# A change to a kernel

A Trainium2 kernel in raw Bass for eight cores. Each change is traced through the code before it is run; then its result is given, and at the end why.

## The inputs

From the reference program:

~~~python
kernel_name = 'mk_dlrm_tower_d1_rec_r8_51d1a9'
~~~

The reference program's inputs, by name, type and shape, before any split over the cores:

~~~text
dense_ctx: float32 [512, 16]
ids: int32 [512, 8]
tbl_0: float32 [1250, 1024]
tbl_1: float32 [1250, 1024]
tbl_2: float32 [1250, 1024]
tbl_3: float32 [1250, 1024]
tbl_4: float32 [12500, 1024]
tbl_5: float32 [1250, 1024]
tbl_6: float32 [1250, 1024]
tbl_7: float32 [1250, 1024]
W_top1: float32 [1040, 512]
b_top1: float32 [512]
W_top2: float32 [512, 256]
b_top2: float32 [256]
W_top3: float32 [256, 1]
L0_rec_Wn1: float32 [1024, 1024]
L0_rec_bn1: float32 [1024]
L0_rec_Wn2: float32 [1024, 1024]
L0_rec_bn2: float32 [1024]
L0_rec_Wa1: float32 [2048, 1024]
L0_rec_ba1: float32 [1024]
L0_rec_Wa2: float32 [1024, 1024]
L0_rec_ba2: float32 [1024]
L0_rec_Wo1: float32 [2048, 1024]
L0_rec_bo1: float32 [1024]
L0_rec_Wo2: float32 [1024, 1024]
L0_rec_bo2: float32 [1024]
L0_rec_not_idx: int32 [2]
L0_rec_and_pairs: int32 [2, 2]
L0_rec_or_pairs: int32 [1, 2]
~~~

## The kernel

This version passes the check below.

~~~python
from contextlib import ExitStack
import concourse.bass as bass
from concourse import mybir
ALU = mybir.AluOpType
ACT = mybir.ActivationFunctionType
AX = mybir.AxisListType
F32 = mybir.dt.float32
F32R = mybir.dt.float32r
I32 = mybir.dt.int32
CORES = 8
P = 128
R = 512 // CORES
H = 1024
KT = H // P
KH = KT // 2
NF = 8
NPAIR = 6
NG = NF // 2
NE = NF + 2
D1, D2, DC = 512, 256, 16
BANK = 512
SQ = 32
HALVES = ((0, KH), (KH, KH))
A2_PARTS = ((0, KH), (4, 2), (6, 2))
QUARTERS = ((0, KH), (KT, KH), (KH, KH), (KT + KH, KH))
def by_rows(layer, parts):
    return [(layer, k, n, c, BANK) for k, n in parts for c in (0, BANK)]
UNITS = (by_rows("n1", HALVES) + by_rows("n2", HALVES) + by_rows("a1", QUARTERS) + by_rows("o1", QUARTERS)
         + by_rows("a2", A2_PARTS)
         + [("o2", k, 2, 0, BANK) for k in (0, 2, 4, 6)]
         + [("o2", 0, KH, BANK, BANK // 2), ("o2", KH, KH, BANK, BANK // 2)]
         + [("t1", 0, 2, 0, D1), ("t1", 2, 2, 0, D1)]
         + [("o2", k, n, BANK + BANK // 2, BANK // 2) for k, n in ((0, 4), (4, 2), (6, 2))]
         + [("t1", 4, 2, 0, D1), ("t1", 6, 1, 0, D1), ("t1", 7, 1, 0, D1), ("t2", 0, 2, 0, D2), ("t2", 2, 2, 0, D2)])
N_UNIT = len(UNITS)
FIRST = {name: [v[0] for v in UNITS].index(name) for name in ("n1", "n2", "a1", "o1", "a2", "o2", "t1", "t2")}
U_N1, U_N2, U_A1, U_O1, U_A2, U_O2, U_T1, U_T2 = FIRST.values()
SPLIT = [u for u in range(N_UNIT) if UNITS[u][0] not in ("t1", "t2")]
U_Z = (U_O2 + 3, U_O2 + 5, SPLIT[-1])
Z_PARTS = ((0, 4), (4, 2), (6, 2))
UNIT = KHUNIT = KH * BANK
RAW_COLUMNS = 9 * UNIT
HI_COLUMNS = 4 * UNIT
IN_FLIGHT = 16
TOP_AT = 20
def split_no(u):
    return SPLIT.index(u)
def unit_columns(u):
    return UNITS[u][2] * UNITS[u][4]
def ring_places(units, columns):
    at, after, head = {}, {}, 0
    for u in units:
        n = unit_columns(u)
        if head + n > columns:
            head = 0
        at[u] = head
        after[u] = max([v + 1 for v in at if v != u and at[v] < head + n and head < at[v] + unit_columns(v)], default=0)
        head += n
    return at, after
RAW_AT, RAW_AFTER = ring_places(range(N_UNIT), RAW_COLUMNS)
HI_AT, HI_AFTER = ring_places(SPLIT, HI_COLUMNS)
B_N1, B_N2, B_A1, B_O1, B_A2, B_O2 = range(6)
SEL_N1, SEL_N2, SEL_A1, SEL_O1, SEL_Z = range(5)
N_SEL = 5
N_BIAS = 6
EK = 2 * N_BIAS
X_W = H
X_TIMES = X_W
X_LESS = X_TIMES + 2 * N_SEL
X_COLS = X_LESS + 1
TOP_K = DC + 1
T_1, T_2, T_IN = 0, D1, D1 + D2
T_COLS = T_IN + R
I_IDS = 0
I_OFFS = I_IDS + NG
I_FIELD = I_OFFS + NG
I_MINE = I_FIELD + NF
I_COLS = I_MINE + 1
C_IDENT, C_SUM = 0, P
C_FIELD_NO = C_SUM + R
C_SECOND = C_FIELD_NO + NF
C_W3 = C_SECOND + 1
C_COLS = C_W3 + D2 // P
WARM_UP = 36
def program(nc, table, ints, consts, extras, top, stream, out):
    V = table.shape[0]
    with ExitStack() as ctx:
        used = [(nc.sbuf_base + 63) // 64 * 64]
        def place(name, shape, dt, at=None):
            size = 4
            for n in shape[1:]:
                size *= n
            if at is None:
                at = used[0]
                used[0] += (size + 31) // 32 * 32
            return nc.alloc_sbuf_tensor_at(name, shape, dt, offset=at)
        def area(size):
            at = used[0]
            used[0] += size
            return at
        at_ring = area(RAW_COLUMNS * 4)
        w_raw = place("w_raw", [P, RAW_COLUMNS], F32, at_ring)
        w_lo = place("w_lo", [P, RAW_COLUMNS], F32R, at_ring)
        w_hi = place("w_hi", [P, HI_COLUMNS], F32R)
        at_x, at_hid = area(2 * H * 4), area(2 * H * 4)
        x = place("x", [P, 2, KT, P], F32R, at_x)
        hid = place("hid", [P, 2, KT, P], F32R, at_hid)
        and1 = [place("and_first", [P, 2, KT, P], F32R, at_x), place("and_second", [P, 2, KT, P], F32R, at_hid)]
        at_rows = [area(H * 4) for _ in range(NG)]
        e_rows = [place(f"e_rows{g}", [P, H], F32, at_rows[g]) for g in range(NG)]
        rest = e_rows[0]
        or1 = place("or1", [P, 2, KT, 2, R], F32R)
        entries = place("entries", [P, KT, NE, R], F32)
        rows_a = place("rows_a", [P, H], F32)
        rows_b = place("rows_b", [P, H], F32, at_rows[2])
        t_rows = place("t_rows", [P, H], F32)
        at_st = area(3 * KT * 2 * R * 4)
        and2 = place("and2", [P, KT, 2, R], F32R, at_st)
        or2 = place("or2", [P, KT, 2, R], F32R, at_st + KT * 2 * R * 4)
        z = place("z", [P, KT, R], F32, at_st + 2 * KT * 2 * R * 4)
        extras_raw = place("extras_raw", [EK, X_COLS], F32, at_st)
        top_sb = place("top_sb", [TOP_K, T_COLS], F32)
        h1 = place("h1", [P, D1 // P, R], F32)
        h2 = place("h2", [P, D2 // P, R], F32)
        ex_hi = place("ex_hi", [EK, X_W], F32R)
        ex = place("ex", [EK, X_W], F32R)
        sel = place("sel", [EK, N_SEL, P], F32R)
        con = place("con", [P, C_COLS], F32)
        y_row = place("y_row", [1, R], F32)
        ints_i = place("ints_i", [P, I_COLS], I32)
        ints_f = place("ints_f", [P, I_COLS], F32)
        e_idx = place("e_idx", [P, NG], I32)
        slot_n0 = place("slot_n0", [P, NPAIR], F32)
        slot_n1 = place("slot_n1", [P, NPAIR], F32)
        slot_in = place("slot_in", [P, NPAIR], F32)
        slot_up = place("slot_up", [P, NPAIR], F32)
        slot_add = place("slot_add", [P, NPAIR], F32)
        slot_no = place("slot_no", [P, NPAIR], F32)
        slot_entry = place("slot_entry", [P, NPAIR], I32)
        slot_is = place("slot_is", [P, NPAIR, NF], F32)
        is_n0 = place("is_n0", [P, NF], F32)
        is_n1 = place("is_n1", [P, NF], F32)
        in_not = place("in_not", [P, NF], F32)
        paired = place("paired", [P, NF], F32)
        unpaired = place("unpaired", [P, NF], F32)
        n_paired = place("n_paired", [P, 1], F32)
        count = place("count", [P, 1], F32)
        inv_count = place("inv_count", [P, 1], F32)
        used_up = place("used_up", [P, NF], F32)
        alone = place("alone", [P, NF], F32)
        w_rest = place("w_rest", [P, NG], F32)
        is_mine = place("is_mine", [P, NF], F32)
        t_pick = place("t_pick", [P, NF], F32)
        t_sum = place("t_sum", [P, 1], F32)
        same = place("same", [P, 1], F32)
        again = place("again", [P, 1], F32)
        t_once = place("t_once", [P, 1], F32)
        w_t = place("w_t", [P, 1], F32)
        nc.sbuf_tensor("fence", [P, used[0] - nc.sbuf_base], mybir.dt.uint8).__enter__()
        acc = [ctx.enter_context(nc.psum_tensor(f"acc{i}", [P, H], F32)) for i in range(2)]
        tps = [ctx.enter_context(nc.psum_tensor(f"tps{i}", [P, KT, P], F32)) for i in range(2)]
        def halved(h):
            return slice(h * KH, (h + 1) * KH)
        sums = [[t[:, h * KH:h * KH + KH // 2, :].rearrange("p k (j b) -> p (k j) b", j=2) for h in range(2)] for t in tps]
        h1_ps = [tps[1][:, f // 2 * KH, f % 2 * R:f % 2 * R + R] for f in range(D1 // P)]
        z_ps = [acc[0][:, 0:BANK], acc[0][:, BANK:BANK + BANK // 2], acc[1][:, 0:BANK // 2]]
        z_tps = [tps[0][:, 0:2, :].rearrange("p k (j b) -> p (k j) b", j=2), tps[0][:, KH, :].rearrange("p (k b) -> p k b", k=2),
                 tps[0][:, 2, :].rearrange("p (k b) -> p k b", k=2)]
        h2_ps = [acc[1][:, BANK + f * R:BANK + f * R + R] for f in range(D2 // P)]
        y_ps = acc[1][0:1, BANK + P:BANK + P + R]
        ident = con[:, C_IDENT:C_IDENT + P]
        half_sum = con[:, C_SUM:C_SUM + R]
        field_no = con[:, C_FIELD_NO:C_FIELD_NO + NF]
        pair_fields = ints_f[:, I_FIELD + 2:I_FIELD + NF]
        n0, n1 = ints_f[:, I_FIELD:I_FIELD + 1], ints_f[:, I_FIELD + 1:I_FIELD + 2]
        def sem(name):
            return ctx.enter_context(nc.semaphore(name))
        ints_in, consts_in, top_in = sem("ints_in"), sem("consts_in"), sem("top_in")
        extras_in = sem("extras_in")
        raw_in = [sem(f"raw_in{i}") for i in range(IN_FLIGHT)]
        hi_set, lo_set, unit_used = sem("hi_set"), sem("lo_set"), sem("unit_used")
        extras_hi, extras_lo = sem("extras_hi"), sem("extras_lo")
        prep, idx_set, entry_set = sem("prep"), sem("idx_set"), sem("entry_set")
        rows_in = [sem(f"rows_in{g}") for g in range(NG)]
        rest_weights, rest_added = sem("rest_weights"), sem("rest_added")
        emb_tp, emb_set, emb_late = sem("emb_tp"), [sem("emb_set0"), sem("emb_set1")], sem("emb_late")
        x_hi, x_lo = sem("x_hi"), sem("x_lo")
        n1_rows, hid_tp, hid_hi, hid_lo = sem("n1_rows"), sem("hid_tp"), sem("hid_hi"), sem("hid_lo")
        n2_rows, t_tp, t_set = sem("n2_rows"), sem("t_tp"), [sem("t_set0"), sem("t_set1")]
        slot_hi, slot_lo = sem("slot_hi"), sem("slot_lo")
        a1_rows, and_tp, and_hi, and_lo = sem("a1_rows"), sem("and_tp"), sem("and_hi"), sem("and_lo")
        o1_rows, or_tp, or_hi, or_lo = sem("o1_rows"), sem("or_tp"), sem("or_hi"), sem("or_lo")
        z_rows, z_tp, z_set = sem("z_rows"), sem("z_tp"), sem("z_set")
        h1_done, h1_set, h2_done, h2_set = sem("h1_done"), sem("h1_set"), sem("h2_done"), sem("h2_set")
        y_done, y_set, stored = sem("y_done"), sem("y_set"), sem("stored")
        HI, LO = 0, 1
        block = ctx.enter_context(nc.Block())
        @block.sync
        def _(sp):
            sp.dma_start(ints_i[:], ints).then_inc(ints_in, 16)
            at = 0
            for u in range(N_UNIT):
                n = unit_columns(u)
                if u in (1, 2):
                    sp.wait_ge(rows_in[u - 1], 16)
                after = max(RAW_AFTER[u], u - IN_FLIGHT + 1)
                if after > 0:
                    sp.wait_ge(unit_used, after)
                sp.dma_start(w_raw[:, RAW_AT[u]:RAW_AT[u] + n],
                             stream[at:at + P * n].rearrange("(p c) -> p c", p=P)).then_inc(raw_in[u % IN_FLIGHT], 16)
                at += P * n
                if u == TOP_AT:
                    sp.dma_start(top_sb[:], top).then_inc(top_in, 16)
            sp.wait_ge(stored, 16)
        @block.gpsimd
        def _(pool):
            pool.wait_ge(idx_set, 1)
            for g in range(NG):
                pool.indirect_dma_start(e_rows[g][:], None, table, bass.IndirectOffsetOnAxis(ap=e_idx[:, g:g + 1], axis=0),
                                        bounds_check=V - 1, oob_is_err=False).then_inc(rows_in[g], 16)
        @block.tensor
        def _(pe):
            def bank(a, b):
                return acc[a][:, b * BANK:(b + 1) * BANK]
            def part_of(x, part, k0):
                return lambda i: x[:, part, k0 + i, :]
            def both_of(x, k0):
                return lambda i: x[:, k0 + i].rearrange("p j b -> p (j b)")
            def hi_pass(u, dst, x_of, stop=False):
                pe.wait_ge(hi_set, split_no(u) + 1)
                _, _, tiles, _, n = UNITS[u]
                for i in range(tiles):
                    ins = pe.matmul(dst, x_of(i), w_hi[:, HI_AT[u] + i * n:HI_AT[u] + (i + 1) * n], start=False, stop=stop and i == tiles - 1)
                return ins
            def lo_pass(u, dst, x_of, stop=False):
                pe.wait_ge(lo_set, split_no(u) + 1)
                _, _, tiles, _, n = UNITS[u]
                for i in range(tiles):
                    ins = pe.matmul(dst, x_of(i), w_lo[:, RAW_AT[u] + i * n:RAW_AT[u] + (i + 1) * n], start=False, stop=stop and i == tiles - 1)
                return ins
            def bias(dst, n, b, kind, start=True):
                pe.matmul(dst, sel[:, kind, :], ex[:, b * BANK:b * BANK + n], start=start, stop=False)
            def transposes(tp, rows, h, done):
                for k in range(h * KH, (h + 1) * KH):
                    ins = pe.transpose(tp[:, k, :], rows[:, k * P:(k + 1) * P], ident)
                ins.then_inc(done, 1)
            def summed_transposes(dst, rows, done):
                for k in range(KH):
                    ins = pe.matmul(dst[:, k, :], rows[:, k * P:(k + 1) * P], half_sum, start=True, stop=True)
                ins.then_inc(done, 1)
            def busy(n):
                for _ in range(n):
                    pe.transpose(tps[1][:, KT - 1, :], ident, ident)
            pe.wait_ge(consts_in, 16)
            busy(WARM_UP)
            for g in range(NG):
                pe.wait_ge(rows_in[g], 16)
                for h in range(2):
                    if g >= 2:
                        pe.wait_ge(emb_set[h], g - 1)
                    transposes(tps[g % 2], e_rows[g], h, emb_tp)
            pe.wait_ge(extras_lo, 1)
            for b in range(2):
                bias(bank(0, b), BANK, b, SEL_N1)
                bias(bank(1, b), BANK, b, SEL_N2)
            for i in range(4):
                u, h, b = U_N1 + i, i // 2, i % 2
                pe.wait_ge(x_hi, 2 * h + 2)
                hi_pass(u, bank(0, b), part_of(x, HI, h * KH))
                lo_pass(u, bank(0, b), part_of(x, HI, h * KH))
                if i == 3:
                    pe.wait_ge(n1_rows, 1)
                    transposes(tps[0], rows_a, 0, hid_tp)
                pe.wait_ge(x_lo, 2 * h + 2)
                hi_pass(u, bank(0, b), part_of(x, LO, h * KH), h == 1).then_inc(unit_used, 1)
            for i in range(4):
                u, h, b = U_N2 + i, i // 2, i % 2
                pe.wait_ge(hid_hi, h + 1)
                hi_pass(u, bank(1, b), part_of(hid, HI, h * KH))
                lo_pass(u, bank(1, b), part_of(hid, HI, h * KH))
                if i == 0:
                    pe.wait_ge(n1_rows, 2)
                    transposes(tps[0], rows_a, 1, hid_tp)
                    for c in range(2):
                        bias(bank(0, c), BANK, c, SEL_A1)
                if i == 3:
                    pe.wait_ge(n2_rows, 1)
                    transposes(tps[1], t_rows, 0, t_tp)
                pe.wait_ge(hid_lo, h + 1)
                hi_pass(u, bank(1, b), part_of(hid, LO, h * KH), h == 1).then_inc(unit_used, 1)
            for i in range(8):
                u, q, b = U_A1 + i, i // 2, i % 2
                xs, k0 = and1[q % 2], q // 2 * KH
                pe.wait_ge(slot_hi, 2 * q + 2)
                hi_pass(u, bank(0, b), part_of(xs, HI, k0))
                lo_pass(u, bank(0, b), part_of(xs, HI, k0))
                if i == 0:
                    pe.wait_ge(n2_rows, 2)
                    transposes(tps[1], t_rows, 1, t_tp)
                pe.wait_ge(slot_lo, 2 * q + 2)
                hi_pass(u, bank(0, b), part_of(xs, LO, k0), q == 3).then_inc(unit_used, 1)
            for b in range(2):
                bias(bank(1, b), BANK, b, SEL_O1)
            for i in range(8):
                u, q, b = U_O1 + i, i // 2, i % 2
                pe.wait_ge(slot_hi, 9 + q % 2)
                pe.wait_ge(slot_lo, 9 + q % 2)
                xs = both_of(or1[:, q % 2], q // 2 * KH)
                hi_pass(u, bank(1, b), xs)
                lo_pass(u, bank(1, b), xs, q == 3).then_inc(unit_used, 1)
                if i in (1, 2):
                    pe.wait_ge(a1_rows, i)
                    summed_transposes(sums[0][i - 1], rows_a[:, (i - 1) * BANK:i * BANK], and_tp)
                if i == 3:
                    for c in range(2):
                        pe.matmul(z_ps[c], sel[:, SEL_Z, :], ex[:, c * BANK:c * BANK + (BANK, BANK // 2)[c]], start=True, stop=False)
                if i == 5:
                    pe.wait_ge(top_in, 16)
                    for h in range(2):
                        pe.wait_ge(t_set[h], 1)
                    for f in range(D1 // P):
                        pe.matmul(h1_ps[f], top_sb[:, T_1 + f * P:T_1 + (f + 1) * P], top_sb[:, T_IN:T_IN + R], start=f % 2 == 0, stop=False)
            for u in range(U_A2, U_O2):
                _, k0, tiles, c0, _ = UNITS[u]
                pe.wait_ge(and_hi, k0 // KH + 1)
                pe.wait_ge(and_lo, k0 // KH + 1)
                xs = both_of(and2, k0)
                if c0 == 0:
                    hi_pass(u, z_ps[0], xs)
                    lo_pass(u, z_ps[0], xs).then_inc(unit_used, 1)
                else:
                    if k0 == 0:
                        pe.wait_ge(o1_rows, 1)
                        pe.matmul(z_ps[2], sel[:, SEL_Z, :], ex[:, BANK + BANK // 2:H], start=True, stop=False)
                    pe.wait_ge(hi_set, split_no(u) + 1)
                    for i in range(2 * tiles):
                        at = HI_AT[u] + i * BANK // 2
                        pe.matmul(z_ps[1 + i % 2], xs(i // 2), w_hi[:, at:at + BANK // 2], start=False, stop=False)
                    pe.wait_ge(lo_set, split_no(u) + 1)
                    for i in range(2 * tiles):
                        at = RAW_AT[u] + i * BANK // 2
                        ins = pe.matmul(z_ps[1 + i % 2], xs(i // 2), w_lo[:, at:at + BANK // 2], start=False, stop=False)
                    ins.then_inc(unit_used, 1)
                if u in (U_A2 + 1, U_A2 + 2):
                    pe.wait_ge(and_lo, 2)
                    pe.wait_ge(o1_rows, u - U_A2)
                    summed_transposes(sums[0][u - U_A2 - 1], rows_b[:, (u - U_A2 - 1) * BANK:(u - U_A2) * BANK], or_tp)
            def o2_unit(u):
                _, k0, tiles, c0, n = UNITS[u]
                pe.wait_ge(or_hi, k0 // KH + 1)
                pe.wait_ge(or_lo, k0 // KH + 1)
                part = 0 if c0 < BANK else 1 if c0 == BANK else 2
                hi_pass(u, z_ps[part], both_of(or2, k0))
                lo_pass(u, z_ps[part], both_of(or2, k0), u in U_Z).then_inc(unit_used, 1)
            def t1_unit(u):
                _, k0, tiles, _, _ = UNITS[u]
                pe.wait_ge(raw_in[u % IN_FLIGHT], 16 * (u // IN_FLIGHT + 1))
                for k in range(k0, k0 + tiles):
                    for f in range(D1 // P):
                        at = (k - k0) * D1 + f * P
                        ins = pe.matmul(h1_ps[f], w_raw[:, RAW_AT[u] + at:RAW_AT[u] + at + P], z[:, k, :], start=False, stop=k == KT - 1 and f % 2 == 1)
                        if k == KT - 1 and f == 1:
                            ins.then_inc(h1_done, 1)
                return ins
            def z_transposes(part):
                k0, tiles = Z_PARTS[part]
                pe.wait_ge(z_rows, part + 1)
                for k in range(tiles):
                    ins = pe.matmul(z_tps[part][:, k, :], rows_a[:, (k0 + k) * P:(k0 + k + 1) * P], half_sum, start=True, stop=True)
                ins.then_inc(z_tp, 1)
            for u in range(U_O2, U_Z[1]):
                o2_unit(u)
            z_transposes(0)
            o2_unit(U_Z[1])
            for f in range(D2 // P):
                pe.matmul(h2_ps[f], top_sb[:, T_2 + f * P:T_2 + (f + 1) * P], top_sb[:, T_IN:T_IN + R], start=f == 0, stop=False)
            pe.wait_ge(z_set, 1)
            t1_unit(U_T1).then_inc(unit_used, 1)
            t1_unit(U_T1 + 1).then_inc(unit_used, 1)
            z_transposes(1)
            for u in range(U_T1 + 2, U_Z[2] + 1):
                o2_unit(u)
            pe.wait_ge(z_set, 2)
            t1_unit(U_Z[2] + 1).then_inc(unit_used, 1)
            z_transposes(2)
            pe.wait_ge(z_set, 3)
            t1_unit(U_T2 - 2).then_inc(unit_used, 1)
            t1_unit(U_T2 - 1).then_inc(h1_done, 1)
            for u in (U_T2, U_T2 + 1):
                pe.wait_ge(raw_in[u % IN_FLIGHT], 16 * (u // IN_FLIGHT + 1))
                pe.wait_ge(h1_set, u - U_T2 + 1)
                for i in range(2):
                    for f in range(D2 // P):
                        at = RAW_AT[u] + i * D2 + f * P
                        ins = pe.matmul(h2_ps[f], w_raw[:, at:at + P], h1[:, 2 * (u - U_T2) + i, :],
                                        start=False, stop=u == N_UNIT - 1 and i == 1 and f == D2 // P - 1)
            ins.then_inc(h2_done, 1)
            pe.wait_ge(h2_set, 1)
            for f in range(D2 // P):
                ins = pe.matmul(y_ps, con[:, C_W3 + f:C_W3 + f + 1], h2[:, f, :], start=f == 0, stop=f == D2 // P - 1)
            ins.then_inc(y_done, 1)
        @block.scalar
        def _(act):
            act.dma_start(con[:], consts).then_inc(consts_in, 16)
            act.dma_start(extras_raw[:], extras).then_inc(extras_in, 16)
            def weights_hi(u):
                act.wait_ge(raw_in[u % IN_FLIGHT], 16 * (u // IN_FLIGHT + 1))
                if HI_AFTER[u] > 0:
                    act.wait_ge(unit_used, HI_AFTER[u])
                n = unit_columns(u)
                act.copy(w_hi[:, HI_AT[u]:HI_AT[u] + n], w_raw[:, RAW_AT[u]:RAW_AT[u] + n]).then_inc(hi_set, 1)
            def read_out(rows, a, b, func, after, ready):
                cols = slice(b * BANK, (b + 1) * BANK)
                act.wait_ge(unit_used, after)
                act.activation(rows[:, cols], acc[a][:, cols], func).then_inc(ready, 1)
            def entry_hi(dst, entry, tiles, ready):
                act.copy(dst, entries[:, tiles, bass.ds(entry, 1), :]).then_inc(ready, 1)
            def halves_of(x):
                return x[:, HI].rearrange("p k (j b) -> p k j b", j=2)
            act.wait_ge(extras_in, 16)
            act.copy(ex_hi[:], extras_raw[:, 0:X_W])
            act.copy(sel[:].rearrange("p s (j b) -> p (s j) b", j=2),
                     extras_raw[:, X_TIMES:X_LESS].unsqueeze(2).broadcast_to([EK, 2 * N_SEL, R])).then_inc(extras_hi, 1)
            weights_hi(0)
            act.wait_ge(ints_in, 16)
            field = [act.value_load(ints_i[0:1, I_FIELD + j:I_FIELD + j + 1], min_val=0, max_val=NF - 1) for j in range(2)]
            act.wait_ge(entry_set, 1)
            slot = [act.value_load(slot_entry[0:1, s:s + 1], min_val=0, max_val=NE - 1) for s in range(NPAIR)]
            for g in range(NG):
                for h in range(2 if g < 2 else 1):
                    act.wait_ge(emb_tp, 2 * g + h + 1)
                    act.copy(entries[:, halved(h), 2 * g:2 * g + 2, :].rearrange("p k j b -> p k (j b)"),
                             tps[g % 2][:, halved(h), :]).then_inc(emb_set[h], 1)
                if g == 0:
                    act.wait_ge(rest_weights, 1)
                    act.activation(rest[:], rest[:], ACT.Copy, scale=w_rest[:, 0:1]).then_inc(rest_added, 1)
            for h in range(2):
                act.wait_ge(emb_set[h], (NG, 2)[h])
                if h == 1:
                    act.wait_ge(emb_late, 2)
                for j in range(2):
                    entry_hi(halves_of(x)[:, halved(h), j:j + 1, :], field[j], halved(h), x_hi)
                weights_hi(1 + h)
            weights_hi(3)
            weights_hi(4)
            read_out(rows_a, 0, 0, ACT.Relu, U_N1 + 3, n1_rows)
            weights_hi(5)
            act.wait_ge(hid_tp, 1)
            act.copy(hid[:, HI, halved(0), :], tps[0][:, halved(0), :]).then_inc(hid_hi, 1)
            read_out(rows_a, 0, 1, ACT.Relu, U_N1 + 4, n1_rows)
            weights_hi(6)
            weights_hi(7)
            act.wait_ge(hid_tp, 2)
            act.copy(hid[:, HI, halved(1), :], tps[0][:, halved(1), :]).then_inc(hid_hi, 1)
            weights_hi(8)
            weights_hi(9)
            read_out(t_rows, 1, 0, ACT.Tanh, U_N2 + 3, n2_rows)
            weights_hi(10)
            act.wait_ge(t_tp, 1)
            act.copy(entries[:, halved(0), NF:NE, :].rearrange("p k j b -> p k (j b)"), tps[1][:, halved(0), :]).then_inc(t_set[0], 1)
            act.wait_ge(t_set[0], 1)
            for j in range(2):
                entry_hi(halves_of(and1[0])[:, halved(0), j:j + 1, :], slot[2 * j], halved(0), slot_hi)
            read_out(t_rows, 1, 1, ACT.Tanh, U_N2 + 4, n2_rows)
            for j in range(2):
                entry_hi(halves_of(and1[1])[:, halved(0), j:j + 1, :], slot[2 * j + 1], halved(0), slot_hi)
            weights_hi(11)
            act.wait_ge(t_set[1], 1)
            for g in range(2):
                for j in range(2):
                    entry_hi(halves_of(and1[g])[:, halved(1), j:j + 1, :], slot[2 * j + g], halved(1), slot_hi)
                weights_hi(12 + g)
            for j in range(2):
                entry_hi(or1[:, j, :, HI:HI + 1, :], slot[4 + j], slice(0, KT), slot_hi)
                weights_hi(14 + j)
            weights_hi(16)
            weights_hi(17)
            for b in range(2):
                read_out(rows_a, 0, b, ACT.Relu, U_A1 + 7 + b, a1_rows)
                weights_hi(18 + b)
            weights_hi(20)
            for h in range(2):
                act.wait_ge(and_tp, h + 1)
                act.copy(and2[:, halved(h), HI, :], sums[0][h]).then_inc(and_hi, 1)
                weights_hi(21 + h)
            for u in range(23, U_A2 + 2):
                weights_hi(u)
            for b in range(2):
                if b == 0:
                    act.wait_ge(rest_added, NG)
                read_out(rows_b, 1, b, ACT.Copy, U_O1 + 7 + b, o1_rows)
                weights_hi(U_A2 + 2 + b)
            weights_hi(U_A2 + 4)
            for h in range(2):
                act.wait_ge(or_tp, h + 1)
                act.activation(or2[:, halved(h), HI, :], sums[0][h], ACT.Relu).then_inc(or_hi, 1)
                weights_hi(U_A2 + 5 + h)
            for u in range(U_O2 + 1, U_T1):
                weights_hi(u)
            def z_copy(part):
                k0, tiles = Z_PARTS[part]
                act.wait_ge(z_tp, part + 1)
                act.copy(z[:, k0:k0 + tiles, :], z_tps[part]).then_inc(z_set, 1)
            z_copy(0)
            for u in range(U_T1 + 2, U_Z[2] + 1):
                weights_hi(u)
            z_copy(1)
            z_copy(2)
            for h in range(2):
                act.wait_ge(h1_done, h + 1)
                act.activation(h1[:, 2 * h:2 * h + 2, :], tps[1][:, h * KH, :].rearrange("p (f b) -> p f b", f=2),
                               ACT.Relu).then_inc(h1_set, 1)
            act.wait_ge(h2_done, 1)
            act.activation(h2[:], acc[1][:, BANK:BANK + P].rearrange("p (f b) -> p f b", f=2), ACT.Relu).then_inc(h2_set, 1)
            act.wait_ge(y_done, 1)
            act.copy(y_row[:], y_ps).then_inc(y_set, 1)
            act.wait_ge(y_set, 1)
            act.dma_start(out.rearrange("b o -> o b"), y_row[:]).then_inc(stored, 16)
        @block.vector
        def _(dve):
            links = [0]
            def link(ins):
                links[0] += 1
                ins.then_inc(prep, 1)
                dve.wait_ge(prep, links[0])
            def weights_lo(u):
                dve.wait_ge(hi_set, split_no(u) + 1)
                n = unit_columns(u)
                dve.tensor_tensor(w_lo[:, RAW_AT[u]:RAW_AT[u] + n], w_raw[:, RAW_AT[u]:RAW_AT[u] + n], w_hi[:, HI_AT[u]:HI_AT[u] + n].bitcast(F32),
                                  ALU.subtract).then_inc(lo_set, 1)
            def entry_lo(dst, hi, entry, tiles, ready):
                dve.tensor_tensor(dst, entries[:, tiles, bass.ds(entry, 1), :], hi.bitcast(F32), ALU.subtract).then_inc(ready, 1)
            def halves_of(x, part):
                return x[:, part].rearrange("p k (j b) -> p k j b", j=2)
            def add_rest(n):
                dve.wait_ge(rest_added, n)
                if n < NG:
                    dve.wait_ge(rows_in[n], 16)
                else:
                    dve.wait_ge(n2_rows, 2)
                rows, w = (e_rows[n], w_rest[:, n:n + 1]) if n < NG else (t_rows, w_t)
                dve.scalar_tensor_tensor(out=rest[:], in0=rows[:], scalar=w[:, 0:1], in1=rest[:],
                                         op0=ALU.mult, op1=ALU.add).then_inc(rest_added, 1)
            dve.wait_ge(ints_in, 16)
            dve.tensor_tensor(e_idx[:], ints_i[:, I_IDS:I_IDS + NG], ints_i[:, I_OFFS:I_OFFS + NG], ALU.add).then_inc(idx_set, 1)
            link(dve.tensor_copy(ints_f[:], ints_i[:]))
            dve.tensor_scalar(slot_n0[:], pair_fields, n0, None, ALU.is_equal)
            dve.tensor_scalar(slot_up[:], pair_fields, -1.0, float(NE - 1), ALU.mult, ALU.add)
            link(dve.tensor_scalar(slot_n1[:], pair_fields, n1, None, ALU.is_equal))
            link(dve.tensor_tensor(slot_in[:], slot_n0[:], slot_n1[:], ALU.max))
            link(dve.tensor_tensor(slot_add[:], slot_in[:], slot_up[:], ALU.mult))
            link(dve.tensor_tensor(slot_add[:], slot_add[:], slot_n0[:], ALU.subtract))
            link(dve.tensor_tensor(slot_no[:], slot_add[:], pair_fields, ALU.add))
            dve.tensor_copy(slot_entry[:], slot_no[:]).then_inc(entry_set, 1)
            dve.wait_ge(consts_in, 16)
            dve.tensor_scalar(is_n0[:], field_no, n0, None, ALU.is_equal)
            dve.tensor_scalar(is_n1[:], field_no, n1, None, ALU.is_equal)
            dve.tensor_tensor(same[:], n0, n1, ALU.is_equal)
            dve.tensor_scalar(is_mine[:], field_no, ints_f[:, I_MINE:I_MINE + 1], None, ALU.is_equal)
            link(dve.tensor_tensor(slot_is[:], pair_fields.unsqueeze(2).broadcast_to([P, NPAIR, NF]),
                                   field_no.unsqueeze(1).broadcast_to([P, NPAIR, NF]), ALU.is_equal))
            dve.tensor_tensor(in_not[:], is_n0[:], is_n1[:], ALU.max)
            dve.scalar_tensor_tensor(out=again[:], in0=same[:], scalar=-1.0, in1=con[:, C_SECOND:C_SECOND + 1], op0=ALU.mult, op1=ALU.mult)
            link(dve.tensor_reduce(paired[:], slot_is[:].rearrange("p s f -> p f s"), AX.X, ALU.max))
            dve.tensor_scalar(unpaired[:], paired[:], -1.0, 1.0, ALU.mult, ALU.add)
            dve.tensor_tensor(used_up[:], paired[:], in_not[:], ALU.max)
            link(dve.tensor_reduce(n_paired[:], paired[:], AX.X, ALU.add))
            dve.tensor_tensor(t_pick[:], is_mine[:], unpaired[:], ALU.mult)
            link(dve.tensor_scalar(count[:], n_paired[:], -1.0, float(NF + NPAIR // 2), ALU.mult, ALU.add))
            dve.tensor_reduce(t_sum[:], t_pick[:], AX.X, ALU.add)
            link(dve.reciprocal(inv_count[:], count[:]))
            dve.scalar_tensor_tensor(out=t_once[:], in0=again[:], scalar=1.0, in1=inv_count[:], op0=ALU.add, op1=ALU.mult)
            link(dve.tensor_scalar(alone[:], used_up[:], 0.0, inv_count[:, 0:1], ALU.is_equal, ALU.mult))
            by_pair = alone[:].rearrange("p (g j) -> p g j", j=2)
            dve.tensor_tensor(w_t[:], t_sum[:], t_once[:], ALU.mult)
            dve.tensor_copy(w_rest[0:R, :], by_pair[0:R, :, 0])
            dve.tensor_copy(w_rest[R:P, :], by_pair[R:P, :, 1]).then_inc(rest_weights, 1)
            dve.wait_ge(rest_weights, 1)
            field = [dve.value_load(ints_i[0:1, I_FIELD + j:I_FIELD + j + 1], min_val=0, max_val=NF - 1) for j in range(2)]
            dve.wait_ge(entry_set, 1)
            slot = [dve.value_load(slot_entry[0:1, s:s + 1], min_val=0, max_val=NE - 1) for s in range(NPAIR)]
            dve.wait_ge(extras_hi, 1)
            dve.scalar_tensor_tensor(out=ex[:], in0=ex_hi[:].bitcast(F32), scalar=extras_raw[:, X_LESS:X_LESS + 1],
                                     in1=extras_raw[:, 0:X_W], op0=ALU.mult, op1=ALU.add).then_inc(extras_lo, 1)
            weights_lo(0)
            add_rest(1)
            for g in range(2, NG):
                dve.wait_ge(emb_tp, 2 * g + 2)
                dve.tensor_copy(entries[:, halved(1), 2 * g:2 * g + 2, :].rearrange("p k j b -> p k (j b)"),
                                tps[g % 2][:, halved(1), :]).then_inc(emb_late, 1)
                if g == 2:
                    add_rest(2)
            for h in range(2):
                dve.wait_ge(emb_set[h], (NG, 2)[h])
                if h == 1:
                    dve.wait_ge(emb_late, 2)
                for j in range(2):
                    dve.wait_ge(x_hi, 2 * h + j + 1)
                    entry_lo(halves_of(x, LO)[:, halved(h), j:j + 1, :], halves_of(x, HI)[:, halved(h), j:j + 1, :],
                             field[j], halved(h), x_lo)
                weights_lo(1 + h)
            weights_lo(3)
            add_rest(3)
            weights_lo(4)
            weights_lo(5)
            dve.wait_ge(hid_hi, 1)
            dve.tensor_tensor(hid[:, LO, halved(0), :], tps[0][:, halved(0), :], hid[:, HI, halved(0), :].bitcast(F32),
                              ALU.subtract).then_inc(hid_lo, 1)
            weights_lo(6)
            weights_lo(7)
            dve.wait_ge(hid_hi, 2)
            dve.tensor_tensor(hid[:, LO, halved(1), :], tps[0][:, halved(1), :], hid[:, HI, halved(1), :].bitcast(F32),
                              ALU.subtract).then_inc(hid_lo, 1)
            weights_lo(8)
            weights_lo(9)
            weights_lo(10)
            def and_lo_part(g, h):
                for j in range(2):
                    dve.wait_ge(slot_hi, 4 * h + 2 * g + j + 1)
                    entry_lo(halves_of(and1[g], LO)[:, halved(h), j:j + 1, :], halves_of(and1[g], HI)[:, halved(h), j:j + 1, :],
                             slot[2 * j + g], halved(h), slot_lo)
            and_lo_part(0, 0)
            and_lo_part(1, 0)
            dve.wait_ge(t_tp, 2)
            dve.tensor_copy(entries[:, halved(1), NF:NE, :].rearrange("p k j b -> p k (j b)"), tps[1][:, halved(1), :]).then_inc(t_set[1], 1)
            dve.wait_ge(t_set[1], 1)
            weights_lo(11)
            for g in range(2):
                and_lo_part(g, 1)
                weights_lo(12 + g)
            for j in range(2):
                dve.wait_ge(slot_hi, 9 + j)
                entry_lo(or1[:, j, :, LO:LO + 1, :], or1[:, j, :, HI:HI + 1, :], slot[4 + j], slice(0, KT), slot_lo)
                weights_lo(14 + j)
            for u in range(16, 20):
                weights_lo(u)
            weights_lo(20)
            for h in range(2):
                dve.wait_ge(and_hi, h + 1)
                dve.tensor_tensor(and2[:, halved(h), LO, :], sums[0][h], and2[:, halved(h), HI, :].bitcast(F32),
                                  ALU.subtract).then_inc(and_lo, 1)
                weights_lo(21 + h)
            add_rest(NG)
            for u in range(23, U_A2 + 5):
                weights_lo(u)
            for h in range(2):
                dve.wait_ge(or_hi, h + 1)
                dve.scalar_tensor_tensor(out=or2[:, halved(h), LO, :], in0=sums[0][h], scalar=0.0,
                                         in1=or2[:, halved(h), HI, :].bitcast(F32), op0=ALU.max, op1=ALU.subtract).then_inc(or_lo, 1)
                weights_lo(U_A2 + 5 + h)
            for u in range(U_O2 + 1, U_Z[1]):
                weights_lo(u)
            def z_read_out(part):
                k0, tiles = Z_PARTS[part]
                cols = slice(k0 * P, (k0 + tiles) * P)
                dve.wait_ge(unit_used, U_Z[part] + 1)
                dve.scalar_tensor_tensor(out=rows_a[:, cols], in0=z_ps[part], scalar=inv_count[:, 0:1], in1=rest[:, cols],
                                         op0=ALU.mult, op1=ALU.add).then_inc(z_rows, 1)
            dve.wait_ge(rest_added, NG + 1)
            z_read_out(0)
            weights_lo(U_Z[1])
            z_read_out(1)
            for u in range(U_T1 + 2, U_Z[2] + 1):
                weights_lo(u)
            z_read_out(2)
def kernel(**inputs):
    import numpy as np
    import concourse.bacc as bacc
    from concourse.bass_utils import run_bass_kernel_spmd
    a = {n: np.asarray(v) for n, v in inputs.items()}
    tables = [a[f"tbl_{f}"] for f in range(NF)]
    offsets = np.cumsum([0] + [t.shape[0] for t in tables[:-1]])
    rec = {n: a["L0_rec_" + n] for n in ("Wn1", "bn1", "Wn2", "bn2", "Wa1", "ba1", "Wa2", "ba2", "Wo1", "bo1", "Wo2", "bo2")}
    fields = np.concatenate([a["L0_rec_not_idx"], a["L0_rec_and_pairs"].reshape(-1), a["L0_rec_or_pairs"].reshape(-1)])
    def by_place(v):
        return np.concatenate([v[:, 0::2], v[:, 1::2]], axis=0)
    second = np.repeat(np.arange(2), R)[:, None]
    consts = np.concatenate([np.eye(P), np.tile(np.eye(R), (2, 1)), np.tile(np.arange(NF), (P, 1)), second,
                             a["W_top3"].reshape(-1, P).T], axis=1).astype(np.float32)
    times = np.zeros((N_BIAS, N_SEL, 2), np.float32)
    for kind, row in ((SEL_N1, B_N1), (SEL_N2, B_N2), (SEL_A1, B_A1)):
        times[row, kind, :] = 1
    for kind, row, n in ((SEL_O1, B_O1, 1), (SEL_Z, B_A2, 2), (SEL_Z, B_O2, 1)):
        times[row, kind, 0] = n
    biases = np.zeros((N_BIAS, H), np.float32)
    for row, b in ((B_N1, rec["bn1"]), (B_N2, rec["bn2"]), (B_A1, rec["ba1"]), (B_O1, rec["bo1"]), (B_A2, rec["ba2"]),
                   (B_O2, rec["bo2"])):
        biases[row] = b
    top = np.zeros((TOP_K, T_IN), np.float32)
    top[:DC, T_1:T_1 + D1], top[DC, T_1:T_1 + D1], top[DC, T_2:T_2 + D2] = a["W_top1"][H:], a["b_top1"], a["b_top2"]
    weights = {"n1": rec["Wn1"], "n2": rec["Wn2"], "a1": rec["Wa1"], "o1": rec["Wo1"], "a2": rec["Wa2"], "o2": rec["Wo2"],
               "t1": a["W_top1"][:H], "t2": a["W_top2"]}
    parts = [weights[name][k * P:(k + n) * P, c:c + m].reshape(n, P, m).transpose(1, 0, 2).reshape(-1) for name, k, n, c, m in UNITS]
    shared = {
        "table": np.concatenate(tables), "consts": consts, "stream": np.concatenate(parts),
        "extras": np.concatenate([np.tile(np.concatenate([biases, times.reshape(N_BIAS, -1)], axis=1), (2, 1)),
                                  np.repeat([0, -1], N_BIAS)[:, None]], axis=1).astype(np.float32),
    }
    in_maps = []
    for c in range(CORES):
        rows = slice(c * R, (c + 1) * R)
        ids = a["ids"][rows]
        in_maps.append({
            **shared,
            "ints": np.concatenate([by_place(ids), by_place(np.tile(offsets, (R, 1))), np.tile(fields, (P, 1)),
                                    np.repeat(fields[:2], R)[:, None]], axis=1).astype(ids.dtype),
            "top": np.concatenate([top, np.concatenate([a["dense_ctx"][rows].T, np.ones((1, R), np.float32)])], axis=1),
        })
    nc = bacc.Bacc("TRN2", target_bir_lowering=False, num_devices=1)
    order = ("table", "ints", "consts", "extras", "top", "stream")
    args = [nc.dram_tensor(n, in_maps[0][n].shape, mybir.dt.from_np(in_maps[0][n].dtype), kind="ExternalInput").ap() for n in order]
    out = nc.dram_tensor("out", (R, 1), F32, kind="ExternalOutput").ap()
    program(nc, *args, out)
    results = run_bass_kernel_spmd(nc, in_maps, core_ids=list(range(CORES))).results
    return np.concatenate([r["out"] for r in results], axis=0)
~~~

## The check

Each version is built for the chip and then run in the instruction-level simulator with its race detector on. The run must end, and the outputs must be finite and agree with the reference within bounds. A version can fail by a data race, a semaphore race, a deadlock, NaN or inf, wrong values, a read of memory that it has not written, or a refusal by the build. The simulator fills memory that was never written with NaN and refuses most reads of bytes that still belong to an earlier tile. The race detector takes semaphore waits and drains, with what follows from them, as order. Queue order serves between TensorE's matmuls and transposes, except in the row-tile case below; on another engine it does not order a compute instruction's write after an earlier compute instruction's read, whatever the distance. It also counts as data races, when nothing orders them, two engines on one PSUM bank and 32-partition quadrant, reads included; two matmuls from different row tiles of one tiling mode into one bank and quadrant; and two Pool instructions in which different Q7 cores both read or both write the same 16 partitions, the cores being counted from each operand's start partition. A wait on an engine's compute instruction covers its earlier compute instructions. Most reads of SBUF or PSUM bytes last written under another tensor's name are refused, padding included.

## Change 1, to the kernel above

~~~diff
--- before.py
+++ after.py
@@ -69,7 +69,7 @@
 X_LESS = X_TIMES + 2 * N_SEL
 X_COLS = X_LESS + 1
 TOP_K = DC + 1
-T_1, T_2, T_IN = 0, D1, D1 + D2
+T_1, T_IN = 0, D1
 T_COLS = T_IN + R
 I_IDS = 0
 I_OFFS = I_IDS + NG
@@ -80,7 +80,8 @@
 C_FIELD_NO = C_SUM + R
 C_SECOND = C_FIELD_NO + NF
 C_W3 = C_SECOND + 1
-C_COLS = C_W3 + D2 // P
+C_B2 = C_W3 + D2 // P
+C_COLS = C_B2 + D2 // P
 WARM_UP = 36
 def program(nc, table, ints, consts, extras, top, stream, out):
     V = table.shape[0]
@@ -167,7 +168,7 @@
         z_tps = [tps[0][:, 0:2, :].rearrange("p k (j b) -> p (k j) b", j=2), tps[0][:, KH, :].rearrange("p (k b) -> p k b", k=2),
                  tps[0][:, 2, :].rearrange("p (k b) -> p k b", k=2)]
         h2_ps = [acc[1][:, BANK + f * R:BANK + f * R + R] for f in range(D2 // P)]
-        y_ps = acc[1][0:1, BANK + P:BANK + P + R]
+        y_ps = acc[1][0:1, BANK // 2:BANK // 2 + R]
         ident = con[:, C_IDENT:C_IDENT + P]
         half_sum = con[:, C_SUM:C_SUM + R]
         field_no = con[:, C_FIELD_NO:C_FIELD_NO + NF]
@@ -372,8 +373,6 @@
                 o2_unit(u)
             z_transposes(0)
             o2_unit(U_Z[1])
-            for f in range(D2 // P):
-                pe.matmul(h2_ps[f], top_sb[:, T_2 + f * P:T_2 + (f + 1) * P], top_sb[:, T_IN:T_IN + R], start=f == 0, stop=False)
             pe.wait_ge(z_set, 1)
             t1_unit(U_T1).then_inc(unit_used, 1)
             t1_unit(U_T1 + 1).then_inc(unit_used, 1)
@@ -393,10 +392,10 @@
                     for f in range(D2 // P):
                         at = RAW_AT[u] + i * D2 + f * P
                         ins = pe.matmul(h2_ps[f], w_raw[:, at:at + P], h1[:, 2 * (u - U_T2) + i, :],
-                                        start=False, stop=u == N_UNIT - 1 and i == 1 and f == D2 // P - 1)
+                                        start=u == U_T2 and i == 0 and f == 0, stop=u == N_UNIT - 1 and i == 1 and f == D2 // P - 1)
             ins.then_inc(h2_done, 1)
-            pe.wait_ge(h2_set, 1)
             for f in range(D2 // P):
+                pe.wait_ge(h2_set, f + 1)
                 ins = pe.matmul(y_ps, con[:, C_W3 + f:C_W3 + f + 1], h2[:, f, :], start=f == 0, stop=f == D2 // P - 1)
             ins.then_inc(y_done, 1)
         @block.scalar
@@ -511,7 +510,8 @@
                 act.activation(h1[:, 2 * h:2 * h + 2, :], tps[1][:, h * KH, :].rearrange("p (f b) -> p f b", f=2),
                                ACT.Relu).then_inc(h1_set, 1)
             act.wait_ge(h2_done, 1)
-            act.activation(h2[:], acc[1][:, BANK:BANK + P].rearrange("p (f b) -> p f b", f=2), ACT.Relu).then_inc(h2_set, 1)
+            for f in range(D2 // P):
+                act.activation(h2[:, f, :], h2_ps[f], ACT.Relu, bias=con[:, C_B2 + f:C_B2 + f + 1]).then_inc(h2_set, 1)
             act.wait_ge(y_done, 1)
             act.copy(y_row[:], y_ps).then_inc(y_set, 1)
             act.wait_ge(y_set, 1)
@@ -634,13 +634,14 @@
                 weights_lo(14 + j)
             for u in range(16, 20):
                 weights_lo(u)
+                if u == 18:
+                    add_rest(NG)
             weights_lo(20)
             for h in range(2):
                 dve.wait_ge(and_hi, h + 1)
                 dve.tensor_tensor(and2[:, halved(h), LO, :], sums[0][h], and2[:, halved(h), HI, :].bitcast(F32),
                                   ALU.subtract).then_inc(and_lo, 1)
                 weights_lo(21 + h)
-            add_rest(NG)
             for u in range(23, U_A2 + 5):
                 weights_lo(u)
             for h in range(2):
@@ -676,7 +677,7 @@
         return np.concatenate([v[:, 0::2], v[:, 1::2]], axis=0)
     second = np.repeat(np.arange(2), R)[:, None]
     consts = np.concatenate([np.eye(P), np.tile(np.eye(R), (2, 1)), np.tile(np.arange(NF), (P, 1)), second,
-                             a["W_top3"].reshape(-1, P).T], axis=1).astype(np.float32)
+                             a["W_top3"].reshape(-1, P).T, a["b_top2"].reshape(-1, P).T], axis=1).astype(np.float32)
     times = np.zeros((N_BIAS, N_SEL, 2), np.float32)
     for kind, row in ((SEL_N1, B_N1), (SEL_N2, B_N2), (SEL_A1, B_A1)):
         times[row, kind, :] = 1
@@ -687,7 +688,7 @@
                    (B_O2, rec["bo2"])):
         biases[row] = b
     top = np.zeros((TOP_K, T_IN), np.float32)
-    top[:DC, T_1:T_1 + D1], top[DC, T_1:T_1 + D1], top[DC, T_2:T_2 + D2] = a["W_top1"][H:], a["b_top1"], a["b_top2"]
+    top[:DC, T_1:T_1 + D1], top[DC, T_1:T_1 + D1] = a["W_top1"][H:], a["b_top1"]
     weights = {"n1": rec["Wn1"], "n2": rec["Wn2"], "a1": rec["Wa1"], "o1": rec["Wo1"], "a2": rec["Wa2"], "o2": rec["Wo2"],
                "t1": a["W_top1"][:H], "t2": a["W_top2"]}
     parts = [weights[name][k * P:(k + n) * P, c:c + m].reshape(n, P, m).transpose(1, 0, 2).reshape(-1) for name, k, n, c, m in UNITS]
~~~

### Trace

1. The diff, hunk by hunk.
- `T_1, T_IN = 0, D1`: the b_top2 columns leave `top_sb`, and `T_COLS` becomes 576.
- `C_B2`, `C_COLS`: two columns are added to `con`.
- `y_ps` moves from acc[1] bank 1, columns 640..703, to acc[1] bank 0, columns 256..319, partition 0.
- The two bias matmuls into `h2_ps` are removed.
- The t2 matmuls get `start=u == U_T2 and i == 0 and f == 0`. The y matmuls wait `h2_set` per `f`.
- ACT reads `h2_ps[f]` in two activations with a bias pointer, each incrementing `h2_set`.
- DVE issues `add_rest(NG)` after `weights_lo(18)` instead of after `weights_lo(22)`.
- Host: `consts` gains `b_top2`, and `top` loses it.

2. Shapes and space. Host `top` is 17 by 512, then 64 columns are joined to give 576 = T_COLS. `C_FIELD_NO` is 192, `C_SECOND` 200, `C_W3` 201, `C_B2` 203 and `C_COLS` 205. The host concatenation gives 128+64+8+1+2+2 = 205, in the same order. `con` takes 820 bytes where it took 812, both rounded to 832. `top_sb` shrinks from 3328 to 2304 bytes. Does any line still name `T_2`? The bias matmul and the host assignment were its two uses, and both are gone. Space and names close.

3. Bias values. `a["b_top2"].reshape(-1, P).T` puts element f*128+p at partition p, column f. `h2_ps[f]` takes `w_raw[:, at:at + P]` with `at = ... + f * P` as stationary operand, so its partition m is hidden output f*128+m. The bias column `C_B2 + f` matches. The Trainium skill (ScalarE: Activation LUTs) gives func(scale*in+bias) with a per-partition pointer, so relu(sum + b) is computed. Formerly the ones row in `T_IN` brought the same term. `C_W3` is unmoved.

4. Has ACT a wait that covers `con`? ACT never waits on `consts_in` itself. It does wait `act.wait_ge(h2_done, 1)`, incremented by a PE matmul issued after `pe.wait_ge(consts_in, 16)`. The earlier `emb_tp` waits give the same chain. The full 16 is waited for, so all columns, 203 and 204 included, have landed under the name `con`. The order follows through semaphores.

5. Start flags on `h2_ps`. The outputs are acc[1] columns 512..575 and 576..639, both in acc[1] bank 1 and over 128 partitions. Trips:
- u=U_T2, i=0, f=0: start=True clears the bits of the whole bank in all four quadrants and writes columns 512..575.
- u=U_T2, i=0, f=1: start=False; the bits of columns 576..639 are clear, so it overwrites the old o1 data there.
- u=U_T2, i=1: both add.
- u=U_T2+1, i=0 and i=1: all add; the last (f=1) has stop=True.
Could the start on f=0 erase an open group in that bank? o1 was read by `read_out(rows_b, 1, 1, ...)`. z_ps[2] is in acc[1] bank 0. The y output has left this bank too. Nothing is open there. The clear-then-overwrite idiom is the one the PSUM page describes for groups with disjoint columns, and it holds because the matmuls run in program order.

6. Is the first h2 write ordered after ACT's read of that bank? The read increments `o1_rows` to 2, and PE waits `o1_rows` for u - U_A2 = 2 before `summed_transposes` into `or_tp`. The new first write comes far later than the removed one did, so this closes. The removed block carried no wait: `top_in` is still waited for at o1's i == 5, before `top_sb` is read for h1.

7. New `y_ps` in acc[1] bank 0. Who else uses that bank late? z_ps[2] = acc[1][:, 0:256], written by the last o2 units and read by DVE in `z_read_out(2)`. Its instruction increments `z_rows` to 3. PE waits `pe.wait_ge(z_rows, part + 1)` with part = 2 in `z_transposes(2)`, before t1's last units, t2 and y. So DVE has finished with the bank before PE writes it. The start clears quadrant 0 of that bank, where z_ps[2] is closed and already read. f=1 then finds the bits set and adds, with stop=True. The columns 256..319 lie within the bank's 0..511.

8. The split wait. y f=0 runs after `h2_set` >= 1 while ACT may still be reading `h2_ps[1]`. Is this a bank collision? ACT reads acc[1] bank 1, while PE writes acc[1] bank 0. These differ, which is exactly what the move of `y_ps` secures; at the old place it would have been a collision. In SBUF, PE reads h2[:, 0, :] while ACT writes h2[:, 1, :], disjoint bytes. y f=1 waits for 2, and the two increments both come from ACT in queue order. `h2_set` ends at 2, with waits 1 and 2, so neither starves. ACT then reads `y_ps` after `y_done`, incremented on the f=1 matmul; the copy is [1,64] to [1,64].

9. Operands of the ACT pair. Input is PSUM fp32 [P,64], bias SBUF fp32 [P,1], output SBUF fp32 [P,64]. These are legal. Both read the finished group after `h2_done`, and neither reads what the other writes.

10. `add_rest(NG)` earlier. It waits `rest_added` >= 4. The increments are ACT's scaling (1) and `add_rest(1)`, `(2)`, `(3)`: four in all, the last issued before `weights_lo(4)`. It then waits `n2_rows` >= 2. ACT's second t_rows read_out comes before `weights_hi(11)`, so `weights_lo(18)`, which waits for `hi_set` 19, already implies it. No cycle appears: by then the instruction waits on nothing not already done.

11. Data of the moved add. It reads `t_rows` (complete), `w_t`, `rest`, and writes `rest` = e_rows[0]. PE's transposes of e_rows[0] finished before ACT's in-place scaling, through `emb_tp` 2. `w_t` comes from DVE before `rest_weights`, whose increment DVE waits on. PE only reads `t_rows`. `rows_b` sits on e_rows[2], not e_rows[0]. `rest` is next read in `z_read_out`, after `dve.wait_ge(rest_added, NG + 1)`.

12. Could the earlier fifth increment let ACT's `act.wait_ge(rest_added, NG)` pass by another increment? The fifth is issued only after DVE has seen 4, so the first four always precede it. When ACT passes, `add_rest(2)` and `(3)` are complete, and overwriting e_rows[2] is ordered. The same holds for the old place.

13. Knock-on on DVE order. `weights_lo(19)` onward is only delayed by one instruction, and `and_lo` is too. PE waits on them but feeds nothing to `add_rest`. The ring tables depend on `UNITS`, which is unchanged, and the `unit_used` counts are unchanged, since no removed matmul carried an increment.

14. Weighing. No fault was found. The riskiest new access is the y matmul into acc[1] bank 0, against DVE's read of z_ps[2] there and ACT's read of `h2_ps[1]`. The first is closed by `pe.wait_ge(z_rows, part + 1)` at part 2, the second by the bank difference. The forecast is that this version passes.

Verdict before the run: it passes the check (chance of passing: 95 in 100).

### Result

The version passed the check. It also gave the right result on a Trainium2 chip.

## Why change 1 passed

A near version failed with a data race:

~~~text
PsumBankConflict: PSUM bank conflict (core 0): PE WRITE(acc1) and the earlier Activation READ(acc1) both use PSUM bank 3, partitions 0-31, and nothing orders them: the earlier instruction is Activation instruction #86 and engine PE is only synchronized with Activation instructions through #85.
Prior Instruction I-1298 : ACT Activation out=[dt.float32@h2_71_set+64:[[128, 128], [1, 64]]] in=[dt.float32@acc1_set+576:[[1024, 128], [1, 64]], dt.float32@con_75_set+204:[[205, 128], [1, 1]], 1, 0] func=ActivationFunctionType.Relu  update:S[h2_set]++1
[cut]
~~~

From that version to this one:

~~~diff
--- before.py
+++ after.py
@@ -169,5 +169,5 @@
                  tps[0][:, 2, :].rearrange("p (k b) -> p k b", k=2)]
         h2_ps = [acc[1][:, BANK + f * R:BANK + f * R + R] for f in range(D2 // P)]
-        y_ps = acc[1][0:1, BANK + P:BANK + P + R]
+        y_ps = acc[1][0:1, BANK // 2:BANK // 2 + R]
         ident = con[:, C_IDENT:C_IDENT + P]
         half_sum = con[:, C_SUM:C_SUM + R]
~~~

The easiest place to break is the split final stage. ACT increments `h2_set` after `h2_ps[0]`, and `pe.wait_ge(h2_set, f + 1)` releases the first y matmul at 1 while ACT may still read `h2_ps[1]`. The line `y_ps = acc[1][0:1, BANK // 2:BANK // 2 + R]` puts that matmul's output in acc[1] bank 0, while both `h2_ps` slices are in acc[1] bank 1.

The near version kept `BANK + P`, columns 640 to 703 of the same bank as `h2_ps`. Its message names the pair: a PE write to acc1, and ACT's read at `acc1_set+576` (`h2_ps[1]`, bias column 204), both in PSUM bank 3, partitions 0-31. PE was ordered only through instruction #85, one short of #86. Disjoint columns do not help. The rule is in the message and on the Trainium skill's PSUM page: two engines need an order per bank and quadrant.

The new bank's earlier owner, `z_ps[2]`, is read by DVE before `z_rows` reaches 3, and PE waits for that in `z_transposes(2)`, ahead of y. The first t2 matmul's `start` replaces the removed bias matmuls' start, and the ACT bias restores `b_top2`.

The trace in hindsight. The forecast was right. Step 8 decided it: it foresaw the collision at the old `y_ps` that the near version then met, and step 7 cleared the new bank through `z_rows`. Step 13 has one false reason: PE "feeds nothing to `add_rest`". PE's `unit_used` increments gate ACT's two `n2_rows` increments, for which `add_rest(NG)` waits; no cycle follows, because those are already past when `weights_lo(18)` runs, as step 10 found. Its "`weights_lo(19)` onward" is also too wide: only `weights_lo(19)` to `weights_lo(22)` and the two `and_lo` subtractions gain an instruction ahead of them, since the old code already had `add_rest(NG)` ahead of `weights_lo(23)`. The result settles the start flags of step 5, the operand legality of step 9 and the moved add of steps 10 to 12. No step rested on left-out lines.

To carry over. When one wait on an evacuation is split so that a matmul starts after the first part, check that the matmul's output lies in another PSUM bank than the part still being read. Then check who last read the bank it moves to, and which wait orders that read.
